# A change to a kernel

A Trainium2 kernel in Tile for eight cores. Each change is traced through the code before it is run; then its result is given, and at the end why.

## The inputs

From the reference program:

~~~python
kernel_name = 'mk_macaron_d1_jaxref_r8_cf4d0b'
~~~

The reference program's inputs, by name, type and shape, before any split over the cores:

~~~text
L0_attn_x: bfloat16 [32, 256, 128]
L0_attn_Wq: bfloat16 [128, 256]
L0_attn_Wk: bfloat16 [128, 256]
L0_attn_Wv: bfloat16 [128, 128]
L0_attn_Wo: bfloat16 [128, 128]
L0_ffn_W1: bfloat16 [128, 512]
L0_ffn_b1: bfloat16 [512]
L0_ffn_A1: bfloat16 [3, 128, 8]
L0_ffn_B1: bfloat16 [3, 8, 512]
L0_ffn_R1: bfloat16 [128, 3]
L0_ffn_W2: bfloat16 [512, 128]
L0_ffn_b2: bfloat16 [128]
L0_ffn_A2: bfloat16 [3, 512, 8]
L0_ffn_B2: bfloat16 [3, 8, 128]
L0_ffn_R2: bfloat16 [512, 3]
~~~

## The kernel

This version passes the check below.

~~~python
from contextlib import ExitStack
import concourse.bass as bass
from concourse import mybir
from concourse.libnrt import (
    PhysicalAddress,
    get_dma_mask_from_physical,
    logical_to_physical_core_id,
)
ACT = mybir.ActivationFunctionType
ALU = mybir.AluOpType
AX = mybir.AxisListType
F32 = mybir.dt.float32
BF16 = mybir.dt.bfloat16
NB = 4
EPS_LN = 1e-5
EPS_Z = 1e-12
def input_shard_spec():
    return {"L0_attn_x": (("core_a", "core_b", "hbm"), None, None)}
LAT = {"PE": 220, "ACT": 150, "DVE": 130, "POOL": 150, "SP": 0}
class Task:
    def __init__(self, gen, prio, t=0.0):
        self.gen, self.prio, self.t = gen, prio, t
        self.end = t
        self.eng = None
        self.req = None
class Flow:
    def __init__(self, slots, weight):
        self.free, self.ev, self.tasks = {}, {}, []
        self.slots, self.count, self.weight = slots, {}, weight
        self.cur = None
        self.log = []
    def add(self, gen, prio, t=0.0):
        task = Task(gen, prio, t)
        self.tasks.append(task)
    def post(self, key, extra=0.0):
        self.ev[key] = self.cur.t + extra
    def rel(self, tag, n):
        self.ev[(tag, n)] = self.cur.t
    def _next(self, task, val=None):
        self.cur = task
        try:
            task.req = task.gen.send(val)
        except StopIteration:
            self.tasks.remove(task)
    def _start(self, task):
        kind, arg = task.req
        if kind == "wait":
            return (max(task.t, self.ev[arg]), None) if arg in self.ev else None
        if kind == "get":
            n = self.count.get(arg, 0)
            if n < self.slots[arg]:
                return task.t, n
            old = (arg, n - self.slots[arg])
            return (max(task.t, self.ev[old]), n) if old in self.ev else None
        best = None
        for e, d in arg.items():
            ready = task.t - (LAT[e] - 60 if task.eng == e and e == "POOL" else 0)
            if task.eng == e == "PE":
                ready = task.t - 200
            at = max(ready, self.free.get(e, 0.0))
            if best is None or at + d < best[2]:
                best = (at, e, at + d)
        return best[0], best[1]
    def run(self):
        for task in list(self.tasks):
            self._next(task)
        while self.tasks:
            pick = None
            for task in list(self.tasks):
                while task in self.tasks and task.req[0] == "wait" and task.req[1] in self.ev:
                    t = self.ev[task.req[1]]
                    if t > task.t:
                        task.t, task.eng = t, None
                    self._next(task)
                if task not in self.tasks:
                    continue
                got = self._start(task)
                if got is None:
                    continue
                key = (got[0] + self.weight * task.prio, task.prio)
                if pick is None or key < pick[0]:
                    pick = (key, task, got)
            assert pick is not None, [t.req for t in self.tasks]
            _, task, (at, val) = pick
            kind, arg = task.req
            self.log.append((at, task.t, kind, val, arg, task.gen.__name__, task.prio))
            if kind == "get":
                self.count[arg] = val + 1
                if at > task.t:
                    task.t, task.eng = at, None
            else:
                task.end = at + arg[val]
                self.free[val] = task.end
                task.t = task.end + LAT[val]
                task.eng = val
            self._next(task, val)
def op(**durs):
    return ("op", durs)
def get(tag):
    return ("get", tag)
def wait(*key):
    return ("wait", key)
def kernel(tc, ins, outs):
    nc = tc.nc
    out = outs[0]
    x_in = ins["L0_attn_x"]
    with ExitStack() as st:
        cst = st.enter_context(tc.tile_pool(name="cst", bufs=1))
        per = st.enter_context(tc.tile_pool(name="per", bufs=1))
        apool = st.enter_context(tc.tile_pool(name="apool", bufs=8))
        psS = st.enter_context(tc.tile_pool(name="psS", bufs=2, space=bass.MemoryType.PSUM))
        psH = st.enter_context(tc.tile_pool(name="psH", bufs=2, space=bass.MemoryType.PSUM))
        psM = st.enter_context(tc.tile_pool(name="psM", bufs=1, space=bass.MemoryType.PSUM))
        psY = st.enter_context(tc.tile_pool(name="psY", bufs=1, space=bass.MemoryType.PSUM))
        def tile_S():
            return psS.tile([128, 1024], F32, name="S", tag="S")
        def tile_H():
            return psH.tile([128, 512], F32, name="H", tag="H")
        mbank = psM.tile([128, 4, 128], F32, name="mbank")
        def tile_M(i, dt):
            v = mbank[:, i % 4, :]
            return v.bitcast(BF16) if dt == BF16 else v
        flow = Flow({"S": 2, "H": 2, "M": 4, "Y": 1, "A": 8}, 150.0)
        xb = [cst.tile([128, 2, 128], BF16, name=f"xb{b}") for b in range(NB)]
        def load_x(b):
            nc.sync.dma_start(out=xb[b][:], in_=x_in[b].rearrange("(p j) d -> p j d", j=2))
        raw1 = cst.tile([128, 27], BF16, name="raw1")
        raww1 = cst.tile([128, 512], BF16, name="raww1")
        rawqk = cst.tile([128, 512], BF16, name="rawqk")
        rawv = cst.tile([128, 128], BF16, name="rawv")
        ra1 = cst.tile([128, 27], BF16, name="ra1")
        w1 = cst.tile([128, 512], BF16, name="w1")
        ra2 = cst.tile([128, 4, 27], BF16, name="ra2")
        w2 = cst.tile([128, 4, 128], BF16, name="w2")
        wqk = cst.tile([128, 512], BF16, name="wqk")
        wv = cst.tile([128, 128], BF16, name="wv")
        wo = cst.tile([128, 128], BF16, name="wo")
        b1z = cst.tile([128, 512], BF16, name="b1z")
        b2z = cst.tile([128, 128], BF16, name="b2z")
        load_x(0)
        nc.scalar.dma_start(out=raw1[:, 0:3], in_=ins["L0_ffn_R1"][:, :])
        nc.sync.dma_start(
            out=raw1[:, 3:27].rearrange("d (e r) -> d e r", e=3),
            in_=ins["L0_ffn_A1"][:, :, :].rearrange("e d r -> d e r"),
        )
        nc.scalar.dma_start(out=raww1[:], in_=ins["L0_ffn_W1"][:, :])
        nc.scalar.preload_act_table_set("natural_log_exp_and_others")
        load_x(1)
        epsl = cst.tile([128, 1], F32, name="epsl")
        nc.vector.memset(epsl[:], EPS_LN)
        idn = cst.tile([128, 128], BF16, name="idn")
        nc.gpsimd.memset(idn[:], 1.0)
        nc.gpsimd.affine_select(idn[:], idn[:], pattern=[[1, 128]], compare_op=ALU.is_equal, fill=0.0, base=0, channel_multiplier=-1)
        nc.vector.memset(b1z[:], 0.0)
        nc.vector.memset(b2z[:], 0.0)
        nc.sync.dma_start(out=b1z[0:24, :], in_=ins["L0_ffn_B1"][:, :, :].rearrange("e r h -> (e r) h"))
        nc.sync.dma_start(out=b1z[24:25, :], in_=ins["L0_ffn_b1"][:].rearrange("(o h) -> o h", o=1))
        load_x(2)
        nc.sync.dma_start(out=ra2[:, :, 0:3], in_=ins["L0_ffn_R2"][:, :].rearrange("(c p) e -> p c e", p=128))
        for e in range(3):
            nc.sync.dma_start(
                out=ra2[:, :, 3 + 8 * e : 11 + 8 * e],
                in_=ins["L0_ffn_A2"][e].rearrange("(c p) r -> p c r", p=128),
            )
        nc.sync.dma_start(out=w2[:], in_=ins["L0_ffn_W2"][:, :].rearrange("(c p) d -> p c d", p=128))
        nc.sync.dma_start(out=b2z[0:24, :], in_=ins["L0_ffn_B2"][:, :, :].rearrange("e r h -> (e r) h"))
        nc.sync.dma_start(out=b2z[24:25, :], in_=ins["L0_ffn_b2"][:].rearrange("(o h) -> o h", o=1))
        nc.sync.dma_start(out=rawqk[:, 0:256], in_=ins["L0_attn_Wq"][:, :])
        nc.sync.dma_start(out=rawqk[:, 256:512], in_=ins["L0_attn_Wk"][:, :])
        nc.sync.dma_start(out=rawv[:], in_=ins["L0_attn_Wv"][:, :])
        load_x(3)
        nc.sync.dma_start(out=wo[:], in_=ins["L0_attn_Wo"][:, :])
        NZ = 2 * NB
        zgs = cst.tile([128, NZ, 2, 128], BF16, name="zgs")
        nc.vector.memset(zgs[:, 0:2, :, 24:128], 0.0)
        cmat = cst.tile([128, 128], BF16, name="cmat")
        nc.vector.tensor_scalar(cmat[:], idn[:], -1.0 / 128.0, None, ALU.add)
        hm = cst.tile([128, 8], F32, name="hm")
        nc.gpsimd.memset(hm[:], 1.0)
        nc.gpsimd.affine_select(hm[:], hm[:], pattern=[[-16, 8]], compare_op=ALU.is_ge, fill=0.0, base=0, channel_multiplier=1)
        nc.gpsimd.affine_select(hm[:], hm[:], pattern=[[16, 8]], compare_op=ALU.is_ge, fill=0.0, base=15, channel_multiplier=-1)
        qz = [cst.tile([128, 2, 8, 256], BF16, name=f"qz{k}") for k in range(2)]
        tri = cst.tile([128, 256], BF16, name="tri")
        nc.gpsimd.memset(tri[:], 1.0)
        nc.gpsimd.affine_select(tri[:], tri[:], pattern=[[1, 256]], compare_op=ALU.is_ge, fill=0.0, base=0, channel_multiplier=-1)
        vaug = [cst.tile([128, 2, 16, 9], BF16, name=f"vaug{k}") for k in range(NB)]
        for k in range(NB):
            nc.gpsimd.memset(vaug[k][:], 1.0)
        nc.gpsimd.memset(zgs[:, 2:NZ, :, 24:128], 0.0)
        nc.gpsimd.memset(qz[1][:], 0.0)
        def mm(o, lhsT, rhs, start, stop):
            nc.tensor.matmul(o, lhsT=lhsT, rhs=rhs, start=start, stop=stop, skip_group_check=True)
        def center(n, parts):
            i = yield get("H")
            p = tile_H()
            src = parts[0][2]
            yield op(PE=n * 0.83)
            mm(p[:, 0:n], cmat[:], src, True, True)
            for dst, (a, b), _, scale in parts:
                e = yield op(ACT=60 + 0.83 * (b - a), DVE=70 + 1.04 * (b - a))
                if e == "ACT":
                    nc.scalar.activation(dst, p[:, a:b], ACT.Copy, scale=scale)
                else:
                    nc.vector.tensor_scalar(dst, p[:, a:b], scale, None, ALU.mult)
            flow.rel("H", i)
        epsname = {}
        def stats(key, src, rs, extra):
            stt = per.tile([128, 2, 6], F32, name=f"stt{key}")
            mv = per.tile([128, 2, 2], F32, name=f"mv{key}")
            ln = per.tile([128, 2], F32, name=f"ln{key}")
            for t in range(2):
                yield op(DVE=202)
                nc.vector.bn_stats(stt[:, t, :], src[:, t, :])
            yield op(DVE=150)
            for t in range(2):
                nc.vector.bn_aggr(mv[:, t, :], stt[:, t, :])
            yield op(ACT=188)
            nc.scalar.activation(ln[:], mv[:, :, 1], ACT.Ln, bias=epsl[:], scale=1.0)
            yield op(ACT=95)
            nc.scalar.activation(rs[:], ln[:], ACT.Exp, scale=-0.5)
            yield from extra(ln)
        def gates(key, g, rs, zg):
            mx = per.tile([128, 2], F32, name=f"mx{key}")
            ee = per.tile([128, 2, 3], F32, name=f"ee{key}")
            sm = per.tile([128, 2], F32, name=f"sm{key}")
            rc = per.tile([128, 2], F32, name=f"rc{key}")
            def wide(v):
                return v[:].unsqueeze(2).to_broadcast([128, 2, 3])
            yield op(DVE=71)
            nc.vector.reduce_max(mx[:], g[:, :, 0:3], axis=AX.X)
            yield op(DVE=75)
            nc.vector.tensor_tensor(ee[:], g[:, :, 0:3], wide(mx), ALU.subtract)
            yield op(DVE=75)
            nc.vector.tensor_tensor(ee[:], ee[:], wide(rs), ALU.mult)
            yield op(ACT=98)
            nc.scalar.activation(ee[:], ee[:], ACT.Exp)
            yield op(DVE=75)
            nc.vector.reduce_sum(sm[:], ee[:], axis=AX.X)
            yield op(DVE=81)
            nc.vector.reciprocal(rc[:], sm[:])
            yield op(DVE=75)
            nc.vector.tensor_tensor(ee[:], ee[:], wide(rc), ALU.mult)
            yield op(DVE=119)
            nc.vector.tensor_tensor(
                zg[:, :, 0:24].rearrange("p t (e r) -> p t e r", e=3),
                g[:, :, 3:27].rearrange("p t (e r) -> p t e r", e=3),
                ee[:].unsqueeze(3).to_broadcast([128, 2, 3, 8]),
                ALU.mult,
            )
        def transposed(key, src0, src1, perm=False):
            i = yield get("M")
            tp = tile_M(i, BF16)
            yield op(PE=140)
            nc.tensor.transpose(tp[:, 0:128], src0, idn[:])
            nc.tensor.transpose(tp[:, 128:256], src1, idn[:])
            o = per.tile([128, 256], BF16, name=f"tr{key}")
            e = yield op(DVE=198, ACT=264)
            if e == "ACT":
                nc.scalar.copy(o[:], tp)
            else:
                nc.vector.tensor_copy(o[:], tp)
            flow.rel("M", i)
            return o
        def relu(h, c2, hp):
            e = yield op(ACT=478, DVE=598)
            o = h[:, 2 * c2 : 2 * c2 + 2, :].rearrange("p a b -> p (a b)")
            if e == "ACT":
                nc.scalar.activation(o, hp, ACT.Relu)
            else:
                nc.vector.tensor_scalar(o, hp, 0.0, None, ALU.max)
        def ffn(key, n, src, dst, done, wide):
            rs = per.tile([128, 2], F32, name=f"rs{key}")
            hr = per.tile([128, 2], F32, name=f"hr{key}")
            zg = zgs[:, n]
            def extra(ln):
                yield op(ACT=95)
                nc.scalar.activation(zg[:, :, 24], ln[:], ACT.Exp, scale=0.5)
                flow.post((key, "rs"))
                yield op(POOL=150)
                nc.gpsimd.tensor_scalar(hr[:], rs[:], 0.5, None, ALU.mult)
                flow.post((key, "hr"))
            flow.add(stats(key, src, rs, extra), flow.cur.prio + 0.1, flow.cur.t)
            flow._next(flow.tasks[-1])
            flow.cur = None
            yield ("wait", "start")
            xT = yield from transposed(key, src[:, 0, :], src[:, 1, :])
            i = yield get("M")
            g = tile_M(i, F32)[:, 0:64].rearrange("p (t c) -> p t c", c=32)
            yield op(PE=50)
            for t in range(2):
                mm(g[:, t, 0:27], xT[:, 128 * t : 128 * t + 128], ra1[:], True, True)
            def base(hp, c2, off):
                for k in range(2):
                    c = 2 * c2 + k
                    mm(hp[:, off + 256 * k : off + 256 * k + 256], w1[:, 128 * c : 128 * c + 128], xT[:], k == 0, False)
            def lora(hp, c2, off):
                for k in range(2):
                    c = 2 * c2 + k
                    mm(hp[:, off + 256 * k : off + 256 * k + 256], b1z[:, 128 * c : 128 * c + 128], zt[:], False, k == 1)
            if wide == "S":
                i0 = yield get("S")
                hp = tile_S()
                yield op(PE=300)
                base(hp, 0, 0)
                yield op(PE=300)
                base(hp, 1, 512)
                flow.cur.t -= 600
            yield ("wait", (key, "rs"))
            yield from gates(key + "a", g, rs, zg)
            flow.rel("M", i)
            zt = yield from transposed(key + "z", zg[:, 0, :], zg[:, 1, :])
            h = per.tile([128, 4, 256], BF16, name=f"h{key}")
            if wide == "H":
                i0 = yield get("H")
                hp = tile_H()
                yield op(PE=300)
                base(hp, 0, 0)
            yield op(PE=300)
            lora(hp, 0, 0)
            pe_t = flow.cur.t
            yield from relu(h, 0, hp[:, 0:512])
            if wide == "H":
                flow.rel("H", i0)
            t_relu0 = flow.cur.t
            flow.cur.t, flow.cur.eng = pe_t, "PE"
            if wide == "H":
                i1 = yield get("H")
                hp = tile_H()
                yield op(PE=600)
                base(hp, 1, 0)
                lora(hp, 1, 0)
                yield from relu(h, 1, hp[:, 0:512])
                flow.rel("H", i1)
            else:
                yield op(PE=300)
                lora(hp, 1, 512)
                yield from relu(h, 1, hp[:, 512:1024])
                flow.rel("S", i0)
            flow.cur.t = max(flow.cur.t, t_relu0)
            i = yield get("M")
            g = tile_M(i, F32)[:, 0:64].rearrange("p (t c) -> p t c", c=32)
            yield op(PE=200)
            for t in range(2):
                for c in range(4):
                    mm(g[:, t, 0:27], h[:, c, 128 * t : 128 * t + 128], ra2[:, c, :], c == 0, c == 3)
            def outbase(o):
                for t in range(2):
                    for c in range(4):
                        mm(o[:, t, :], h[:, c, 128 * t : 128 * t + 128], w2[:, c, :], c == 0 and t == 0, False)
            if wide == "S":
                i2 = yield get("H")
                o = tile_H()[:, 0:256].rearrange("p (t c) -> p t c", c=128)
                yield op(PE=512)
                outbase(o)
                flow.cur.t -= 512
            yield from gates(key + "b", g, rs, zg)
            flow.rel("M", i)
            zt = yield from transposed(key + "y", zg[:, 0, :], zg[:, 1, :])
            if wide == "H":
                i2 = yield get("H")
                o = tile_H()[:, 0:256].rearrange("p (t c) -> p t c", c=128)
                yield op(PE=512)
                outbase(o)
            yield op(PE=128)
            for t in range(2):
                mm(o[:, t, :], zt[:, 128 * t : 128 * t + 128], b2z[:], False, t == 1)
            yield ("wait", (key, "hr"))
            yield op(DVE=420)
            for t in range(2):
                nc.vector.scalar_tensor_tensor(dst[:, t, :], o[:, t, :], hr[:, t : t + 1], src[:, t, :], ALU.mult, ALU.add)
            flow.rel("H", i2)
            flow.post(done)
        kTs = {}
        def copy_any(dst, src, n):
            e = yield op(ACT=60 + 0.83 * n, DVE=70 + 1.04 * n)
            if e == "ACT":
                nc.scalar.copy(dst, src)
            else:
                nc.vector.tensor_copy(dst, src)
        def apre(b, src):
            key = f"A{b}"
            rs = per.tile([128, 2], F32, name=f"rs{key}")
            def none(ln):
                return
                yield
            yield from stats(key, src, rs, none)
            dg = per.tile([128, 2, 128], BF16, name=f"dg{key}")
            yield op(DVE=220)
            for t in range(2):
                nc.vector.tensor_scalar(dg[:, t, :], idn[:], rs[:, t : t + 1], None, ALU.mult)
            i = yield get("H")
            tp = tile_H()
            yield op(PE=140)
            for t in range(2):
                mm(tp[:, 128 * t : 128 * t + 128], src[:, t, :], dg[:, t, :], True, True)
            xT = per.tile([128, 256], BF16, name=f"xT{key}")
            yield from copy_any(
                xT[:].rearrange("d (p j) -> d j p", j=2), tp[:, 0:256].rearrange("d (j p) -> d j p", j=2), 256
            )
            flow.rel("H", i)
            i = yield get("H")
            qp = tile_H()
            yield op(PE=256)
            for hf in range(2):
                mm(qp[:, 256 * hf : 256 * hf + 256], wqk[:, 128 * hf : 128 * hf + 128], xT[:], True, True)
            t_x = flow.cur.t
            qT = per.tile([128, 2, 256], BF16, name=f"qT{key}")
            yield from copy_any(qT[:].rearrange("p a b -> p (a b)"), qp[:, 0:512], 512)
            flow.rel("H", i)
            t_q = flow.cur.t
            z = qz[b % 2]
            def fill():
                if b >= 2:
                    yield wait("Sdone", b - 2)
                if b == 0:
                    for hf in range(2):
                        for h2 in range(4):
                            yield op(DVE=260)
                            for h in (2 * h2, 2 * h2 + 1):
                                nc.vector.tensor_scalar(z[:, hf, h, :], qT[:, hf, :], hm[:, h : h + 1], None, ALU.mult)
                            flow.post(("q", b, hf, h2 // 2))
                else:
                    for h in range(8):
                        yield op(SP=550)
                        nc.sync.dma_start(out=z[16 * h : 16 * h + 16, :, h, :], in_=qT[16 * h : 16 * h + 16, :, :])
                    for hf in range(2):
                        for h2 in range(2):
                            flow.post(("q", b, hf, h2), 2000)
            me = flow.cur
            flow.add(fill(), me.prio, t_q)
            flow._next(flow.tasks[-1])
            flow.cur = me
            me.t, me.eng = t_x, None
            i = yield get("H")
            kp = tile_H()
            yield op(PE=256)
            for hf in range(2):
                mm(kp[:, 256 * hf : 256 * hf + 256], wqk[:, 256 + 128 * hf : 384 + 128 * hf], xT[:], True, True)
            kT = per.tile([128, 2, 256], BF16, name=f"kT{key}")
            yield from copy_any(kT[:].rearrange("p a b -> p (a b)"), kp[:, 0:512], 512)
            kTs[b] = kT
            flow.rel("H", i)
            flow.post(("k", b))
            i = yield get("H")
            vp = tile_H()
            yield op(PE=128)
            for kb in range(2):
                mm(vp[:, 128 * kb : 128 * kb + 128], xT[:, 128 * kb : 128 * kb + 128], wv[:], True, True)
            yield from copy_any(
                vaug[b][:, :, :, 0:8].rearrange("p k h e -> p (k h) e"),
                vp[:, 0:256].rearrange("p (kh e) -> p kh e", e=8),
                256,
            )
            flow.rel("H", i)
            flow.post(("v", b))
        TILES = ((0, 0, 0), (0, 0, 1), (1, 0, 0), (0, 1, 0), (0, 1, 1), (1, 1, 0))
        As = {}
        def squares(b):
            yield wait("k", b)
            kT, z = kTs[b], qz[b % 2]
            for n, (kb, hf, g4) in enumerate(TILES):
                yield wait("q", b, hf, g4 if kb == 0 else 1)
                i = yield get("S")
                S = tile_S()
                yield op(PE=530)
                for s in range(2):
                    o = S[:, 512 * s : 512 * s + 512]
                    if kb == 0:
                        h0 = 4 * g4 + 2 * s
                        mm(o, kT[:, hf, 0:128], z[:, hf, h0 : h0 + 2, :], True, True)
                    else:
                        mm(o, kT[:, hf, 128:256], z[:, hf, 4 * s : 4 * s + 4, 128:256], True, True)
                t_pe = flow.cur.t
                if n == 5:
                    flow.post(("Sdone", b))
                me = flow.cur
                flow.add(square(b, n, S, i), me.prio, t_pe)
                flow._next(flow.tasks[-1])
                flow.cur = me
                me.eng = "PE"
        def square(b, n, S, i):
            kb, hf, g4 = TILES[n]
            ia = yield get("A")
            A = apool.tile([128, 1024], BF16, name="A")
            yield op(ACT=904)
            nc.scalar.activation(A[:], S[:], ACT.Square, scale=0.25, bias=1.0)
            flow.rel("S", i)
            nh = 8 if kb else 4
            yield op(POOL=1033 if kb else 579)
            dg = A[:].rearrange("p (h c) -> p h c", h=nh)[:, :, 0:128]
            nc.gpsimd.affine_select(dg, dg, pattern=[[0, nh], [1, 128]], compare_op=ALU.is_ge, fill=0.0, base=0, channel_multiplier=-1)
            As[b, n] = (A, ia)
            flow.post(("A", b, n))
        def finish(b, x1b, x2b):
            key = f"Y{b}"
            va = vaug[b]
            vf = va[:].rearrange("p k h e -> p k (h e)")
            yield wait("v", b)
            yield wait("A", b, 0)
            iy = yield get("Y")
            yp = psY.tile([128, 512], F32, name="yp", tag="yp")
            y = yp[:, 0:288].rearrange("p (t c) -> p t c", c=144)
            yield op(PE=220)
            mm(y[:, 0, :], tri[:, 0:128], vf[:, 0, :], True, False)
            mm(y[:, 1, :], tri[:, 128:256], vf[:, 0, :], False, False)
            mm(y[:, 1, :], tri[:, 0:128], vf[:, 1, :], False, False)
            for n, (kb, hf, g4) in enumerate(TILES):
                yield wait("A", b, n)
                A, ia = As[b, n]
                yield op(PE=200)
                for i in range(8 if kb else 4):
                    hd = 8 * hf + 4 * g4 + i
                    if kb == 0:
                        for t in range(2):
                            mm(y[:, t, 9 * hd : 9 * hd + 9], A[:, 256 * i + 128 * t : 256 * i + 128 * t + 128], va[:, 0, hd, :], False, False)
                    else:
                        mm(y[:, 1, 9 * hd : 9 * hd + 9], A[:, 128 * i : 128 * i + 128], va[:, 1, hd, :], False, n == 5 and i == 7)
                flow.rel("A", ia)
            flow.post(("AVdone", b))
            y4 = y.rearrange("p t (h e) -> p t h e", e=9)
            rd = per.tile([128, 2, 16], F32, name=f"rd{key}")
            yn = per.tile([128, 2, 128], BF16, name=f"yn{key}")
            yield op(DVE=98)
            nc.vector.tensor_scalar(rd[:], y4[:, :, :, 8], 2.0 * EPS_Z, None, ALU.add)
            yield op(DVE=269)
            nc.vector.reciprocal(rd[:], rd[:])
            yield op(DVE=335)
            nc.vector.tensor_tensor(
                yn[:].rearrange("p t (h e) -> p (t h) e", e=8),
                yp[:, 0:288].rearrange("p (th e) -> p th e", e=9)[:, :, 0:8],
                rd[:].rearrange("p t h -> p (t h)").unsqueeze(2).to_broadcast([128, 32, 8]),
                ALU.mult,
            )
            flow.rel("Y", iy)
            yT = yield from transposed(key, yn[:, 0, :], yn[:, 1, :])
            i = yield get("H")
            o = tile_H()
            yv = yT[:].rearrange("f (p j) -> f j p", j=2)
            yield op(PE=128)
            for j in range(2):
                mm(o[:, 128 * j : 128 * j + 128], yv[:, j, :], wo[:], True, True)
            yield op(DVE=331)
            nc.vector.tensor_tensor(
                x2b[:].rearrange("p t c -> p (t c)"), o[:, 0:256], x1b[:].rearrange("p t c -> p (t c)"), ALU.add
            )
            flow.rel("H", i)
            flow.post(("x2", b))
        x1 = [per.tile([128, 2, 128], BF16, name=f"x1_{b}") for b in range(NB)]
        x2 = [per.tile([128, 2, 128], BF16, name=f"x2_{b}") for b in range(NB)]
        xo = [per.tile([128, 2, 128], BF16, name=f"xo_{b}") for b in range(NB)]
        recv = per.tile([128, NB, 8, 2, 128], BF16, name="recv")
        outv = out.rearrange("(r b) (p j) d -> p r b j d", r=8, j=2)
        with tc.collective(replica_groups=[list(range(8))], shared_outs=[recv[:]], sems=NB) as cc:
            state = {"first": True}
            def ship(b):
                for arm in tc.SwitchCoreId([mybir.EngineType.Pool, mybir.EngineType.SP], n=128):
                    rank = arm.logical % 8
                    p0 = logical_to_physical_core_id(arm.logical - rank, 0)
                    dst = PhysicalAddress.from_phys(p0)
                    if rank == 0:
                        if state["first"]:
                            cc.wait_entry_barrier(synchronizes=[recv[:]])
                        inc = 0
                        for r in range(1, 8):
                            src = logical_to_physical_core_id(arm.logical + r, 0)
                            inc += bin(get_dma_mask_from_physical(src, p0)).count("1")
                        cc.wait_inc(cc.sems[b], inc, acquire=[recv[:, b]])
                        nc.sync.dma_start(out=outv[:, 0, b], in_=xo[b][:])
                        nc.sync.dma_start(out=outv[:, 1:8, b], in_=recv[:, b, 1:8])
                    else:
                        cc.remote_dma(
                            recv[:, b, rank],
                            xo[b][:],
                            remote_sem=cc.sems[b],
                            pid=dst.pnc,
                            routing_id=dst.rid,
                            dma_engine_mask=get_dma_mask_from_physical(int(arm), p0),
                        )
                state["first"] = False
            def first(b):
                yield from ffn(f"F{b}", b, xb[b], x1[b], ("x1", b), "S" if b < 2 else "H")
            def second(b):
                yield wait("x1", b)
                yield from apre(b, x1[b])
            def third(b):
                yield wait("x2", b)
                yield from ffn(f"G{b}", NB + b, x2[b], xo[b], ("xo", b), "S" if b >= 2 else "H")
            def send(b):
                yield wait("xo", b)
                yield wait("A", NB - 1, 5)
                yield op(POOL=600)
                ship(b)
            flow.ev["start"] = 0.0
            flow.add(center(27, ((ra1[:, 0:3], (0, 3), raw1[:], 1.0), (ra1[:, 3:27], (3, 27), raw1[:], 0.125))), -3, 2700)
            flow.add(center(512, ((w1[:], (0, 512), raww1[:], 1.0),)), -2, 3200)
            for b in range(NB):
                flow.add(first(b), b, (2050, 3200, 4700, 8500)[b])
            flow.add(center(512, ((wqk[:], (0, 512), rawqk[:], 1.0),)), -1, 7500)
            flow.add(center(128, ((wv[:], (0, 128), rawv[:], 1.0),)), -1, 7600)
            def scale2():
                yield op(POOL=200)
                nc.gpsimd.tensor_scalar(ra2[:, :, 3:27], ra2[:, :, 3:27], 0.125, None, ALU.mult)
            flow.add(scale2(), -1, 6000)
            for b in range(NB):
                flow.add(second(b), b)
                flow.add(squares(b), b + 0.5)
                flow.add(finish(b, x1[b], x2[b]), b + 0.4)
                flow.add(third(b), 5 + b)
                flow.add(send(b), 20 + b)
            flow.run()
~~~

## The check

Each version is built for the chip and then run in the instruction-level simulator with its race detector on. The run must end, and the outputs must be finite and agree with the reference within bounds. A version can fail by a data race, a semaphore race, a deadlock, NaN or inf, wrong values, a read of memory that it has not written, or a refusal by the build. The simulator fills memory that was never written with NaN and refuses most reads of bytes that still belong to an earlier tile. Tile gives a tile its slot at its first write; tiles of one tag take their slots in the order in which the code first writes them, while other ready work may be reordered; a deadlock over slots is found when the kernel is built.

## Change 1, to the kernel above

~~~diff
--- before.py
+++ after.py
@@ -16,6 +16,14 @@
 EPS_Z = 1e-12
 def input_shard_spec():
     return {"L0_attn_x": (("core_a", "core_b", "hbm"), None, None)}
+TICK = 3413.0
+PRIO = {
+    "first": (0.0, 1.0, 2.0, 3.0),
+    "second": (0.0, 0.9, 1.9, 2.9),
+    "squares": (1.3, 2.3, 3.3, 4.3),
+    "finish": (1.2, 2.2, 3.2, 4.2),
+    "third": (4.0, 5.0, 6.0, 7.0),
+}
 LAT = {"PE": 220, "ACT": 150, "DVE": 130, "POOL": 150, "SP": 0}
 class Task:
     def __init__(self, gen, prio, t=0.0):
@@ -29,6 +37,7 @@
         self.slots, self.count, self.weight = slots, {}, weight
         self.cur = None
         self.log = []
+        self.ticks = {}
     def add(self, gen, prio, t=0.0):
         task = Task(gen, prio, t)
         self.tasks.append(task)
@@ -54,6 +63,8 @@
             return (max(task.t, self.ev[old]), n) if old in self.ev else None
         best = None
         for e, d in arg.items():
+            if e == "PE":
+                d = self.pe(d, max(task.t, self.free.get(e, 0.0)))
             ready = task.t - (LAT[e] - 60 if task.eng == e and e == "POOL" else 0)
             if task.eng == e == "PE":
                 ready = task.t - 200
@@ -61,6 +72,9 @@
             if best is None or at + d < best[2]:
                 best = (at, e, at + d)
         return best[0], best[1]
+    def pe(self, d, at):
+        warm = self.ticks.get(int(at // TICK) - 1, 0) >= 3060
+        return max(d[0] * (0.513 if warm else 0.833), 25.0 * d[1])
     def run(self):
         for task in list(self.tasks):
             self._next(task)
@@ -89,7 +103,12 @@
                 if at > task.t:
                     task.t, task.eng = at, None
             else:
-                task.end = at + arg[val]
+                d = arg[val]
+                if val == "PE":
+                    k = int(at // TICK)
+                    self.ticks[k] = self.ticks.get(k, 0) + d[0]
+                    d = self.pe(d, at)
+                task.end = at + d
                 self.free[val] = task.end
                 task.t = task.end + LAT[val]
                 task.eng = val
@@ -194,7 +213,7 @@
             i = yield get("H")
             p = tile_H()
             src = parts[0][2]
-            yield op(PE=n * 0.83)
+            yield op(PE=(n, 1))
             mm(p[:, 0:n], cmat[:], src, True, True)
             for dst, (a, b), _, scale in parts:
                 e = yield op(ACT=60 + 0.83 * (b - a), DVE=70 + 1.04 * (b - a))
@@ -250,7 +269,7 @@
         def transposed(key, src0, src1, perm=False):
             i = yield get("M")
             tp = tile_M(i, BF16)
-            yield op(PE=140)
+            yield op(PE=(256, 2))
             nc.tensor.transpose(tp[:, 0:128], src0, idn[:])
             nc.tensor.transpose(tp[:, 128:256], src1, idn[:])
             o = per.tile([128, 256], BF16, name=f"tr{key}")
@@ -286,7 +305,7 @@
             xT = yield from transposed(key, src[:, 0, :], src[:, 1, :])
             i = yield get("M")
             g = tile_M(i, F32)[:, 0:64].rearrange("p (t c) -> p t c", c=32)
-            yield op(PE=50)
+            yield op(PE=(54, 2))
             for t in range(2):
                 mm(g[:, t, 0:27], xT[:, 128 * t : 128 * t + 128], ra1[:], True, True)
             def base(hp, c2, off):
@@ -300,9 +319,9 @@
             if wide == "S":
                 i0 = yield get("S")
                 hp = tile_S()
-                yield op(PE=300)
+                yield op(PE=(512, 2))
                 base(hp, 0, 0)
-                yield op(PE=300)
+                yield op(PE=(512, 2))
                 base(hp, 1, 512)
                 flow.cur.t -= 600
             yield ("wait", (key, "rs"))
@@ -313,9 +332,9 @@
             if wide == "H":
                 i0 = yield get("H")
                 hp = tile_H()
-                yield op(PE=300)
+                yield op(PE=(512, 2))
                 base(hp, 0, 0)
-            yield op(PE=300)
+            yield op(PE=(512, 2))
             lora(hp, 0, 0)
             pe_t = flow.cur.t
             yield from relu(h, 0, hp[:, 0:512])
@@ -326,20 +345,20 @@
             if wide == "H":
                 i1 = yield get("H")
                 hp = tile_H()
-                yield op(PE=600)
+                yield op(PE=(1024, 4))
                 base(hp, 1, 0)
                 lora(hp, 1, 0)
                 yield from relu(h, 1, hp[:, 0:512])
                 flow.rel("H", i1)
             else:
-                yield op(PE=300)
+                yield op(PE=(512, 2))
                 lora(hp, 1, 512)
                 yield from relu(h, 1, hp[:, 512:1024])
                 flow.rel("S", i0)
             flow.cur.t = max(flow.cur.t, t_relu0)
             i = yield get("M")
             g = tile_M(i, F32)[:, 0:64].rearrange("p (t c) -> p t c", c=32)
-            yield op(PE=200)
+            yield op(PE=(216, 8))
             for t in range(2):
                 for c in range(4):
                     mm(g[:, t, 0:27], h[:, c, 128 * t : 128 * t + 128], ra2[:, c, :], c == 0, c == 3)
@@ -350,7 +369,7 @@
             if wide == "S":
                 i2 = yield get("H")
                 o = tile_H()[:, 0:256].rearrange("p (t c) -> p t c", c=128)
-                yield op(PE=512)
+                yield op(PE=(1024, 8))
                 outbase(o)
                 flow.cur.t -= 512
             yield from gates(key + "b", g, rs, zg)
@@ -359,9 +378,9 @@
             if wide == "H":
                 i2 = yield get("H")
                 o = tile_H()[:, 0:256].rearrange("p (t c) -> p t c", c=128)
-                yield op(PE=512)
+                yield op(PE=(1024, 8))
                 outbase(o)
-            yield op(PE=128)
+            yield op(PE=(256, 2))
             for t in range(2):
                 mm(o[:, t, :], zt[:, 128 * t : 128 * t + 128], b2z[:], False, t == 1)
             yield ("wait", (key, "hr"))
@@ -390,7 +409,7 @@
                 nc.vector.tensor_scalar(dg[:, t, :], idn[:], rs[:, t : t + 1], None, ALU.mult)
             i = yield get("H")
             tp = tile_H()
-            yield op(PE=140)
+            yield op(PE=(256, 2))
             for t in range(2):
                 mm(tp[:, 128 * t : 128 * t + 128], src[:, t, :], dg[:, t, :], True, True)
             xT = per.tile([128, 256], BF16, name=f"xT{key}")
@@ -400,7 +419,7 @@
             flow.rel("H", i)
             i = yield get("H")
             qp = tile_H()
-            yield op(PE=256)
+            yield op(PE=(512, 2))
             for hf in range(2):
                 mm(qp[:, 256 * hf : 256 * hf + 256], wqk[:, 128 * hf : 128 * hf + 128], xT[:], True, True)
             t_x = flow.cur.t
@@ -433,7 +452,7 @@
             me.t, me.eng = t_x, None
             i = yield get("H")
             kp = tile_H()
-            yield op(PE=256)
+            yield op(PE=(512, 2))
             for hf in range(2):
                 mm(kp[:, 256 * hf : 256 * hf + 256], wqk[:, 256 + 128 * hf : 384 + 128 * hf], xT[:], True, True)
             kT = per.tile([128, 2, 256], BF16, name=f"kT{key}")
@@ -443,7 +462,7 @@
             flow.post(("k", b))
             i = yield get("H")
             vp = tile_H()
-            yield op(PE=128)
+            yield op(PE=(256, 2))
             for kb in range(2):
                 mm(vp[:, 128 * kb : 128 * kb + 128], xT[:, 128 * kb : 128 * kb + 128], wv[:], True, True)
             yield from copy_any(
@@ -462,7 +481,7 @@
                 yield wait("q", b, hf, g4 if kb == 0 else 1)
                 i = yield get("S")
                 S = tile_S()
-                yield op(PE=530)
+                yield op(PE=(1024, 2))
                 for s in range(2):
                     o = S[:, 512 * s : 512 * s + 512]
                     if kb == 0:
@@ -500,14 +519,14 @@
             iy = yield get("Y")
             yp = psY.tile([128, 512], F32, name="yp", tag="yp")
             y = yp[:, 0:288].rearrange("p (t c) -> p t c", c=144)
-            yield op(PE=220)
+            yield op(PE=(432, 3))
             mm(y[:, 0, :], tri[:, 0:128], vf[:, 0, :], True, False)
             mm(y[:, 1, :], tri[:, 128:256], vf[:, 0, :], False, False)
             mm(y[:, 1, :], tri[:, 0:128], vf[:, 1, :], False, False)
             for n, (kb, hf, g4) in enumerate(TILES):
                 yield wait("A", b, n)
                 A, ia = As[b, n]
-                yield op(PE=200)
+                yield op(PE=(72, 8))
                 for i in range(8 if kb else 4):
                     hd = 8 * hf + 4 * g4 + i
                     if kb == 0:
@@ -536,7 +555,7 @@
             i = yield get("H")
             o = tile_H()
             yv = yT[:].rearrange("f (p j) -> f j p", j=2)
-            yield op(PE=128)
+            yield op(PE=(256, 2))
             for j in range(2):
                 mm(o[:, 128 * j : 128 * j + 128], yv[:, j, :], wo[:], True, True)
             yield op(DVE=331)
@@ -591,20 +610,20 @@
                 yield op(POOL=600)
                 ship(b)
             flow.ev["start"] = 0.0
-            flow.add(center(27, ((ra1[:, 0:3], (0, 3), raw1[:], 1.0), (ra1[:, 3:27], (3, 27), raw1[:], 0.125))), -3, 2700)
-            flow.add(center(512, ((w1[:], (0, 512), raww1[:], 1.0),)), -2, 3200)
+            def scale2():
+                yield op(DVE=160)
+                nc.vector.tensor_scalar(ra2[:, :, 3:27], ra2[:, :, 3:27], 0.125, None, ALU.mult)
+            flow.free.update(ACT=2750.0, POOL=7300.0, DVE=650.0)
+            flow.add(center(27, ((ra1[:, 0:3], (0, 3), raw1[:], 1.0), (ra1[:, 3:27], (3, 27), raw1[:], 0.125))), -3, 3200)
+            flow.add(center(512, ((w1[:], (0, 512), raww1[:], 1.0),)), -2, 4300)
+            flow.add(scale2(), -1, 7000)
+            flow.add(center(512, ((wqk[:], (0, 512), rawqk[:], 1.0),)), -1, 8900)
+            flow.add(center(128, ((wv[:], (0, 128), rawv[:], 1.0),)), -1, 9300)
             for b in range(NB):
-                flow.add(first(b), b, (2050, 3200, 4700, 8500)[b])
-            flow.add(center(512, ((wqk[:], (0, 512), rawqk[:], 1.0),)), -1, 7500)
-            flow.add(center(128, ((wv[:], (0, 128), rawv[:], 1.0),)), -1, 7600)
-            def scale2():
-                yield op(POOL=200)
-                nc.gpsimd.tensor_scalar(ra2[:, :, 3:27], ra2[:, :, 3:27], 0.125, None, ALU.mult)
-            flow.add(scale2(), -1, 6000)
-            for b in range(NB):
-                flow.add(second(b), b)
-                flow.add(squares(b), b + 0.5)
-                flow.add(finish(b, x1[b], x2[b]), b + 0.4)
-                flow.add(third(b), 5 + b)
+                flow.add(first(b), PRIO["first"][b], (2300, 4300, 5200, 9500)[b])
+                flow.add(second(b), PRIO["second"][b])
+                flow.add(squares(b), PRIO["squares"][b])
+                flow.add(finish(b, x1[b], x2[b]), PRIO["finish"][b])
+                flow.add(third(b), PRIO["third"][b])
                 flow.add(send(b), 20 + b)
             flow.run()
~~~

### Trace

1. Hunks in order.
 - `TICK` and `PRIO` are added: scheduling constants, no buffer.
 - `Flow.__init__` gains `self.ticks`.
 - `_start` turns a PE duration tuple into nanoseconds through `pe`, which is added. `run` does the same and counts ticks.
 - Every `yield op(PE=...)` in `center`, `transposed`, `ffn`, `apre`, `squares` and `finish` becomes a tuple. No matmul operand, tile shape, tag or start flag changes.
 - The last hunk moves `scale2` from `nc.gpsimd` to `nc.vector` on `ra2`, presets `flow.free`, shifts the start times of the centers and of `first`, and takes priorities from `PRIO`. This reorders the emission of code that touches `ra1`, `w1`, `wqk`, `wv`, `ra2` and all pool tags.

2. Are the tuples handled everywhere? `_start` rebinds `d` before `at + d`, and `run` rebinds `d = self.pe(d, at)` before `task.end = at + d`. Ops with PE in `arg` have no other engine, and the other engines keep floats. `self.log` only stores `arg`. No type error arises.

3. Is the moved `scale2` legal? `nc.vector.tensor_scalar(ra2[:, :, 3:27], ...)` is BF16 in SBUF, with a constant multiply on VectorE. Operand and engine are legal.

4. What orders a consumer behind its producer? Tile derives dependencies from the order in which the Python code emits instructions. That order is the order of picks in `run`, with key `got[0] + self.weight * task.prio` and weight 150. `ffn` waits only for `"start"`, `(key, "rs")` and `(key, "hr")`. No `wait` names `ra1`, `w1` or `ra2`. Each first read must therefore be picked after its `center`, by key alone.

5. First trip, F0 (prio 0, start 2300), with `flow.free` ACT=2750, DVE=650 and PE unset.
 - Stats (prio 0.1) takes DVE 2300 to 2502; its t is then 2632.
 - F0 gets M slot 0 at key 2300. Its transposes take PE at 2300 for max(256*0.833, 50) = 213, ending at 2513; t = 2733.
 - The second `bn_stats` has key 2632+15 = 2647 and takes DVE to 2834.
 - The xT copy: ACT starts at max(2733, 2750) = 2750 and ends at 3014; DVE would end at 2834+198 = 3032. ACT wins, with key 2750.
 - The `ra1` center (prio -3, start 3200) has key 3200-450 = 2750. The tie goes to the lower priority number, so the center takes its H slot first. Its PE op has at = 3200 and key 2750 again, so it is picked: 27 columns give max(22.5, 25) = 25, ending at 3225; t = 3445.
 - The F0 copy follows: ACT to 3014, t = 3164.

6. Is `ra1` written before F0 reads it?
 - The aggregation takes DVE 2964 to 3114 at key 2979.
 - Center part 0 has key 3445-450 = 2995 and is picked: ACT 3445 to 3507.5, t = 3657.5.
 - F0 gets M slot 1 at key 3164. Its gate matmul then has at = max(3164, 3225) = 3225, key 3225.
 - Center part 1 has key 3657.5-450 = 3207.5. That is 17.5 below 3225, so `ra1[:, 3:27]` is emitted first. The margin is thin, but `ra1` is complete before `mm(g[:, t, 0:27], ..., ra1[:], ...)`.

7. Is `w1` written before F0 reads it?
 - The gate matmul runs PE 3225 to 3275, since max(54*0.833, 50) = 50. F0 then has t = 3275+220 = 3495 and eng = PE.
 - F0 has `wide == "S"` because b < 2. It asks `get("S")`: count 0 is below 2, so at = 3495, key 3495.
 - The next request is `op(PE=(512, 2))`. Because `task.eng == e == "PE"`, ready = 3495-200 = 3295. PE is free at 3275, so at = 3295 and key = 3295.
 - The center that writes `w1` now starts at 4300 with prio -2. Its first request, `get("H")`, has key 4300-300 = 4000. H has a free slot, and nothing lowers that key.
 - Hence 3495 and 3295 are both picked before 4000. `base(hp, 0, 0)` is emitted and reads `w1[:, 128 * c : 128 * c + 128]` for c = 0 and 1.
 - The second op, `base(hp, 1, 512)`, starts near 3722: 512*0.833 = 426.5 gives end 3721.5 and t = 3941.5, less 200 is 3741.5. That key too is below 4000, so chunks c = 2 and 3 are also read first.

8. Could another line write `w1` earlier? The DMA fills `raww1`, not `w1`. `w1` appears as a destination only in `center(512, ((w1[:], ...` and there is no memset of it. All four column chunks are unwritten when F0's base matmuls are emitted. The later center write would be ordered after those reads, as a write after a read.

9. A check against the earlier numbers, to test the method: there the center had start 3200, key 2900, and F0's gate matmul ended at 2874, so its `get("S")` had key 3094. The center came first and occupied PE from 3200 to 3625. F0's base then had key 3625, while the center's evacuation had key 3845-300 = 3545. `w1` was written first by 80. The shift to 4300 removes exactly that order.

10. Would anything close the gap at runtime? Semaphores follow recorded dependencies, and at emission of `base` no earlier write to `w1` is recorded. Tile keeps the reader before the later writer.

11. Remaining places, briefly. F1 (start 4300, prio 1) begins at key 4450, after the `w1` center is first picked, so F0 is the first faulty reader. The S and H tags hold two tiles each, with `get` demanding release of tile n-2, so code order stays feasible for slots. Whether the cross-tag waits (M held while H is wanted) ever close a cycle under the new priorities would need the whole schedule, and it is not needed for the finding.

12. Weighing: the `w1` read is certain, since it follows from fixed numbers in a deterministic emission loop, with a margin of about 500 on the first op. F0's base matmuls are among the first matmuls of the kernel. The forecast is that the check stops at a read of `w1` bytes that nothing has written. NaN further on would be the later symptom of the same read, and a refusal by the builder is a lesser possibility.

Verdict before the run: it reads memory that it has not written, or goes out of bounds (chance of passing: 4 in 100).

### Result

The version read memory that it had not written, or went out of bounds.

~~~text
concourse.bass_interp.WorkerFailure: Worker process crashed during simulation: 1 (exit code 1), 2 (exit code 1), 3 (exit code 1), 4 (exit code 1), 5 (exit code 1), 6 (exit code 1), 8 (exit code 1)
Worker 1 raised RuntimeError: Attempt to read data for sbuf tensor w1_125 (id: 15) accessed memory that's uninitialized
(The other workers' errors are in this exception's `raised`, and on stderr.)
~~~

## Trying a fix

Step 7 of the trace found this fault. The `w1_125` of worker 1's message is the tile `w1`: `base(hp, 0, 0)` is emitted at key 3295, before the center moved to 4300 asks for H at key 4000. Emission needs recorded milestones in place of start times; `ra1`, `ra2`, `wqk` and `wv` rest on the same luck.

~~~diff
--- before.py
+++ after.py
@@ -210,5 +210,5 @@
         def mm(o, lhsT, rhs, start, stop):
             nc.tensor.matmul(o, lhsT=lhsT, rhs=rhs, start=start, stop=stop, skip_group_check=True)
-        def center(n, parts):
+        def center(key, n, parts):
             i = yield get("H")
             p = tile_H()
@@ -223,4 +223,5 @@
                     nc.vector.tensor_scalar(dst, p[:, a:b], scale, None, ALU.mult)
             flow.rel("H", i)
+            flow.post((key,))
         epsname = {}
         def stats(key, src, rs, extra):
@@ -304,4 +305,5 @@
             yield ("wait", "start")
             xT = yield from transposed(key, src[:, 0, :], src[:, 1, :])
+            yield wait("ra1")
             i = yield get("M")
             g = tile_M(i, F32)[:, 0:64].rearrange("p (t c) -> p t c", c=32)
@@ -317,4 +319,5 @@
                     c = 2 * c2 + k
                     mm(hp[:, off + 256 * k : off + 256 * k + 256], b1z[:, 128 * c : 128 * c + 128], zt[:], False, k == 1)
+            yield wait("w1")
             if wide == "S":
                 i0 = yield get("S")
@@ -357,4 +360,5 @@
                 flow.rel("S", i0)
             flow.cur.t = max(flow.cur.t, t_relu0)
+            yield wait("ra2")
             i = yield get("M")
             g = tile_M(i, F32)[:, 0:64].rearrange("p (t c) -> p t c", c=32)
@@ -418,4 +422,5 @@
             )
             flow.rel("H", i)
+            yield wait("wqk")
             i = yield get("H")
             qp = tile_H()
@@ -461,4 +466,5 @@
             flow.rel("H", i)
             flow.post(("k", b))
+            yield wait("wv")
             i = yield get("H")
             vp = tile_H()
@@ -614,10 +620,11 @@
                 yield op(DVE=160)
                 nc.vector.tensor_scalar(ra2[:, :, 3:27], ra2[:, :, 3:27], 0.125, None, ALU.mult)
+                flow.post(("ra2",))
             flow.free.update(ACT=2750.0, POOL=7300.0, DVE=650.0)
-            flow.add(center(27, ((ra1[:, 0:3], (0, 3), raw1[:], 1.0), (ra1[:, 3:27], (3, 27), raw1[:], 0.125))), -3, 3200)
-            flow.add(center(512, ((w1[:], (0, 512), raww1[:], 1.0),)), -2, 4300)
+            flow.add(center("ra1", 27, ((ra1[:, 0:3], (0, 3), raw1[:], 1.0), (ra1[:, 3:27], (3, 27), raw1[:], 0.125))), -3, 3200)
+            flow.add(center("w1", 512, ((w1[:], (0, 512), raww1[:], 1.0),)), -2, 4300)
             flow.add(scale2(), -1, 7000)
-            flow.add(center(512, ((wqk[:], (0, 512), rawqk[:], 1.0),)), -1, 8900)
-            flow.add(center(128, ((wv[:], (0, 128), rawv[:], 1.0),)), -1, 9300)
+            flow.add(center("wqk", 512, ((wqk[:], (0, 512), rawqk[:], 1.0),)), -1, 8900)
+            flow.add(center("wv", 128, ((wv[:], (0, 128), rawv[:], 1.0),)), -1, 9300)
             for b in range(NB):
                 flow.add(first(b), PRIO["first"][b], (2300, 4300, 5200, 9500)[b])
~~~

Each reader can be emitted only after the last write of its weight tile has been posted, so `w1` is recorded as written before `base`. The waits sit ahead of the S or H request they guard; F0 keeps only an M slot across the `w1` wait, and a center needs no M slot. The remaining risk is a cycle between M and H slots under the new priorities, or a second ordering fault hidden until now. Chance of passing: 84 in 100.

The patched version passed the check.

The run confirms that the failing read is gone and that no cross-tag cycle stops the build; the patched version was not run on a chip. The patch cures the fault: each wait stands before a weight tile's readers. The waits on `ra1` and `ra2` stand ahead of an M request, not of an S or H request. It keeps the PE timing, start times and priorities, but F0's S request and gates are now emitted after `w1`'s evacuation. The waits on `ra1`, `ra2`, `wqk` and `wv` were not tested alone.

## Why change 1 failed

The order in which `Flow.run` picks tasks is the order of emission, and Tile records dependencies in that order; a write emitted after a read is only a write after a read. The rule comes from the code and the message. Before the change a gap of 80 between two keys of a cost estimate protected `w1`, not a wait. On a chip (not run) the matmul would use whatever SBUF held, so batch 0 could come out wrong.

The trace in hindsight. Step 7 decided it, and its keys recount. Two phrases are off, and neither touches the finding. Step 7 has the second `base` op start near 3722, which is when the first ends; it starts at 3741.5, the key given there. Step 4 speaks of a `center` for each buffer, but `ra2` has none: its DMAs and `scale2` write it. Step 9 holds in the passing code, and step 6's margin of 17.5 for `ra1` also holds; in the patched version `yield wait("ra1")` replaces that margin. Step 11 left open whether waits across tags could close a cycle: the failing version reached simulation, so its build found no such deadlock, and the patched version, whose waits alter the schedule, passed as well. Step 10 rests on Tile's recorded dependencies, and the message agrees with it. The pass shows that the check finds no further fault in the patched version; it does not show whether change 1 also reads `ra2`, `wqk` or `wv` too early, because the patch adds waits for those tiles as well.

To carry over. When emission order comes from a cost model, any retiming of start times, durations or priorities requires recomputing the keys of each buffer's writer and first reader, unless an explicit wait, or program order (inside one generator, before `flow.run()`, or before the `flow.add` of the reader's task), puts the writer first.
